# Adaptive-norm state-space block with chunked scan and a sign-weight feed-forward layer

A Trainium2 kernel in raw Bass, and a series of changes to it. Each change is traced through the code, then its result is given.

The kernel has a prologue, a main part and a tail. The prologue normalises `x` into the float32r pair `h_hi` and `h_lo`, forms the modulation vectors and the gate, and computes softplus step sizes and chunked decay sums on two blocks `pb` of 128 batch-and-head rows, which go to DRAM scratch. The main part walks `Step(gp, b)` over group pairs and batches, with four chunks of 128 tokens and four slots per chunk; the tail projects the result and applies the feed-forward layer. Each engine runs its own queue inside a block, and semaphores order the queues: in the prologue `a_v`, `a_act` and `a_pool` number the decay work of DVE, the scalar engine and Pool, while `mod_pe`, `wt_pe`, `w_act` and `w_pool` pace the `wm`, `wraw` and `wst` slots and the PSUM banks.

## The inputs

The reference program's inputs, by name, type and shape:

~~~text
L0_attn_input_: float32 [4, 512, 512]
L0_attn_in_proj_w: float32 [3136, 512]
L0_attn_conv1d_weight: float32 [2048, 1, 4]
L0_attn_conv1d_bias: float32 [2048]
L0_attn_z_bias: float32 [1024]
L0_attn_D: float32 [64]
L0_attn_out_proj_w: float32 [512, 1024]
L0_ffn_weight: float32 [512, 512]
L0_ffn_bias: float32 [512]
L0_c: float32 [4, 512]
L0_wmod: float32 [512, 3072]
~~~

## The kernel

This version passes the check below. Parts that the changes do not touch are left out, as marked.

~~~python
from contextlib import ExitStack
import concourse.bass as bass
from concourse import mybir
F32 = mybir.dt.float32
F32R = mybir.dt.float32r
ALU = mybir.AluOpType
ACT = mybir.ActivationFunctionType
P = 128
NB, L, D = 4, 512, 512
DI, NG, NS, NH = 1024, 8, 64, 64
HD = DI // NH
HG = NH // NG
KC = D // P
Q = 128
NC = L // Q
GP = NG // 2
NT = 6
KS = 4
BIG = 16384.0
DT_MAX = 87.0
EPS = 1e-5
R_MASK, R_NEG, R_POS, R_ALL = 0, 64, 80, 96
GROUPS = [[0, 1], [2, 3]] + [[m] for m in range(4, 18)]
FS = [1, 3, 6, 9, 12, 15]
W_SLOT = [6, 7, 10, 11, 14, 15, 18, 19, 22, 23, 26, 27]
PREP = 1
class Step:
    def __init__(self, gp, b):
        self.gp, self.b = gp, b
    def n(self, per_step, off):
        return self.gp * (4 * per_step) + (per_step * self.b + off)
    def next(self):
        return Step(self.gp, self.b + 1) if self.b < 3 else Step(self.gp + 1, 0)
    def prev(self):
        return Step(self.gp, self.b - 1) if self.b else Step(self.gp - 1, 3)
    @property
    def par(self):
        return self.b % 2
# ... lines 39 to 43 left out
def adaln_kernel(nc, x, w_in, conv_w, conv_b, z_bias, d_skip, w_out, w_ffn, b_ffn, cond, w_mod, out):
    with ExitStack() as ctx:
        s = Shared()
        def sb(name, shape, dt=F32):
            return ctx.enter_context(nc.sbuf_tensor(name, shape, dt))
        s.bank = [ctx.enter_context(nc.psum_tensor(f"bank{i}", [P, 512], F32)) for i in range(8)]
# ... lines 50 to 52 left out
        s.y_d = nc.dram_tensor("y_scratch", (NG * P, NB * L), F32).ap()
        s.ea_d = nc.dram_tensor("ea_scratch", (NB * NH, L), F32).ap()
        s.dd_d = nc.dram_tensor("dd_scratch", (NB * NH, L), F32).ap()
        s.a_d = nc.dram_tensor("a_scratch", (2, NB * NH, L), F32).ap()
        s.na_d = nc.dram_tensor("na_scratch", (2, NB * NH, L), F32).ap()
        s.cd_d = nc.dram_tensor("cd_scratch", (NH, NB * NC), F32).ap()
        s.g_d = nc.dram_tensor("gate_scratch", (2, NB, D), F32).ap()
        with ExitStack() as main_ctx:
            def sbm(name, shape, dt=F32):
                return main_ctx.enter_context(nc.sbuf_tensor(name, shape, dt))
            s.h_hi = sbm("h_hi", [P, NB, KC, L], F32R)
            s.h_lo = sbm("h_lo", [P, NB, KC, L], F32R)
            s.w_hi = sbm("w_hi", [P, NT, KC, P], F32R)
            s.w_lo = sbm("w_lo", [P, NT, KC, P], F32R)
            s.R = sbm("R", [R_ALL, 2, 2, HG * Q], F32R)
            s.Lm = sbm("Lm", [R_ALL, 2, 2, Q], F32R)
# ... lines 69 to 79 left out
def prologue(nc, s, x, w_in, conv_w, conv_b, z_bias, d_skip, cond, w_mod):
    with ExitStack() as ctx:
        def sb(name, shape, dt=F32):
            return ctx.enter_context(nc.sbuf_tensor("p_" + name, shape, dt))
        def sem(name):
            return ctx.enter_context(nc.semaphore("p_" + name))
        scT = sb("scT", [P, KC, NB])
        wm = sb("wm", [P, 2, KC, D])
        xt, xn = sb("xt", [P, 4, D]), sb("xn", [P, 2, D])
        st, mv, rstd = sb("st", [P, 2, 6]), sb("mv", [P, 2, 2]), sb("rstd", [P, 2, 2])
        half, minus_one = sb("half", [P, 1]), sb("minus_one", [P, 1])
        hf = sb("hf", [P, 2, L])
        stage = sb("stage", [R_ALL, HG * Q])
        lstage = sb("lstage", [R_ALL, Q])
        wa_hi, wa_lo = sb("wa_hi", [P, KC, 192], F32R), sb("wa_lo", [P, KC, 192], F32R)
        wraw, wst = sb("wraw", [P, 2, D]), sb("wst", [P, 2, 2 * P])
        rows, rabs, rsg = sb("rows", [NB, 2, D]), sb("rabs", [NB, 2, D]), sb("rsg", [NB, 2, D])
        c4, th4, sc4 = rsg[:, 0, :], rabs[:, 0, :], rabs[:, 1, :]
        chunk_on = sb("chunk_on", [P, L])
        dcol, dhalf = sb("dcol", [P, 1]), sb("dhalf", [P, 1])
        R_, E_, DEN, SV, TT_, PL, DT, TMP = [sb(f"a{i}", [P, 2, L]) for i in range(8)]
        cde = sb("cde", [P, 2, NC])
        wa_raw = TMP[0:NH, 0, :]
        d_c, d_wa, d_small, d_scr, d_gate = sem("d_c"), sem("d_wa"), sem("d_small"), sem("d_scr"), sem("d_gate")
        d_x, d_wm, d_w = [sem(f"d_x{i}") for i in range(4)], [sem(f"d_wm{i}") for i in range(2)], [sem(f"d_w{i}") for i in range(2)]
        konst, kcopy = sem("konst"), sem("kcopy")
        sc_ready, sct_pe, sct_ready = sem("sc_ready"), sem("sct_pe"), sem("sct_ready")
        th_ready, mod_pe, mod_ready = sem("th_ready"), sem("mod_pe"), sem("mod_ready")
        gate_abs, gate_v, gate_ready = sem("gate_abs"), sem("gate_v"), sem("gate_ready")
        ln_bn, ln_st, ln_eps, ln_rs, ln_n = sem("ln_bn"), sem("ln_st"), sem("ln_eps"), sem("ln_rs"), sem("ln_n")
        t_pe, h_hi, h_act = sem("t_pe"), sem("h_hi"), sem("h_act")
        h_lo = [sem("h_lo_pool"), sem("h_lo_dve")]
        wa_pe, wa_act, wa_dve, dh_ready = sem("wa_pe"), sem("wa_act"), sem("wa_dve"), sem("dh_ready")
        wt_pe, w_act, w_pool = sem("wt_pe"), sem("w_act"), sem("w_pool")
        a_pe, a_act, a_v, a_pool, we_pe, we_ev = sem("a_pe"), sem("a_act"), sem("a_v"), sem("a_pool"), sem("we_pe"), sem("we_ev")
        N_SMALL = 10 + 2
        A_DT, A_SUM, A_END, A_DD, A_LO, A_ALL = 14, 16, 17, 18, 19, 19
        B_ABS, B_EXP, B_HI, B_EA, B_CD, B_WE, B_NEG, B_ALL = 1, 2, 3, 4, 5, 6, 7, 7
        SEC = [1, 0, 4, 3, 2, 5]
        MOD, DTB, GATE, WB, WE = (s.bank[6], s.bank[2]), s.bank[0:2], s.bank[3:5], s.bank[5:7], (s.bank[7], s.bank[0])
        block = ctx.enter_context(nc.Block())
        @block.sync
        def _(sp):
            wmv = w_mod.rearrange("(k p) n -> p k n", p=P)
            xv = x.rearrange("b (t p) d -> (b t) p d", p=P)
            def load_x(i):
                if i >= 4:
                    sp.wait_ge(ln_n, i - 3)
                sp.dma_start(xt[:, i % 4, :], xv[i]).then_inc(d_x[i % 4], 16)
            def load_section(n):
                if n >= 2:
                    sp.wait_ge(mod_pe, n - 1)
                sp.dma_start(wm[:, n % 2, :, :], wmv[:, :, SEC[n] * D:(SEC[n] + 1) * D]).then_inc(d_wm[n % 2], 16)
            def load_weights(t):
                if t >= 2:
                    sp.wait_ge(wt_pe, 2 * (t - 2) + 2)
                sp.dma_start(wraw[:, t % 2, :], w_in[tile_rows(0, t):tile_rows(0, t) + P, :]).then_inc(d_w[t % 2], 16)
            sp.dma_start(c4, cond).then_inc(d_c, 16)
            load_section(0)
            load_x(0)
            load_x(1)
            load_section(1)
            load_x(2)
            load_x(3)
            sp.dma_start(wa_raw, w_in[2 * DI + 2 * NG * NS:, :]).then_inc(d_wa, 16)
            for i in range(4, 16):
                load_x(i)
            load_section(2)
            load_section(3)
            for t in range(NT):
                load_weights(t)
            load_section(4)
            load_section(5)
            for pb in range(2):
                rows2 = slice(pb * P, pb * P + P)
                sp.wait_ge(a_v, A_ALL * pb + A_DD)
                sp.dma_start(s.dd_d[rows2, :], DEN[:, pb, :]).then_inc(d_scr, 16)
                sp.wait_ge(a_v, A_ALL * pb + A_LO)
                sp.dma_start(s.a_d[0, rows2, :], E_[:, pb, :]).then_inc(d_scr, 16)
                sp.dma_start(s.a_d[1, rows2, :], SV[:, pb, :]).then_inc(d_scr, 16)
                sp.wait_ge(a_act, B_ALL * pb + B_NEG)
                sp.dma_start(s.na_d[0, rows2, :], R_[:, pb, :]).then_inc(d_scr, 16)
                sp.wait_ge(a_pool, 4 * pb + 4)
                sp.dma_start(s.na_d[1, rows2, :], DT[:, pb, :]).then_inc(d_scr, 16)
                sp.dma_start(s.ea_d[rows2, :], TT_[:, pb, :]).then_inc(d_scr, 16)
                for q in range(2):
                    b = 2 * pb + q
                    with nc.allow_non_contiguous_dma(reason="a few decays per head"):
                        sp.dma_start(s.cd_d[:, b * NC:(b + 1) * NC], cde[64 * q:64 * q + 64, pb, :]).then_inc(d_scr, 16)
            sp.wait_ge(gate_ready, 2)
            sp.dma_start(s.g_d.rearrange("g b d -> b g d"), rows[:, :, :]).then_inc(d_gate, 16)
            sp.wait_ge(d_scr, 16 * 16)
            sp.wait_ge(d_gate, 16)
        @block.gpsimd
        def _(pool):
            pool.memset(half[:, :], -0.5)
            pool.memset(minus_one[:, :], -1.0).then_inc(konst, 1)
            pool.wait_ge(konst, 1)
            pool.memset(s.ident[:, :], 0.0).then_inc(konst, 1)
            pool.wait_ge(konst, 2)
            pool.affine_select(out=s.ident[:, :], in_=s.ident[:, :], compare_op=ALU.not_equal, fill=1.0,
                               base=0, pattern=[[-1, P]], channel_multiplier=1).then_inc(konst, 1)
            pool.wait_ge(konst, 3)
            pool.memset(wa_hi[:, :, :].bitcast(F32), 0.0).then_inc(konst, 1)
            pool.wait_ge(konst, 4)
            pool.memset(wa_lo[:, :, :].bitcast(F32), 0.0).then_inc(konst, 1)
            def low_part(n):
                b, k = n // KC, n % KC
                pool.wait_ge(h_act, n + 1)
                pool.tensor_tensor(s.h_lo[:, b, k, :], hf[:, n % 2, :], s.h_hi[:, b, k, :].bitcast(F32),
                                   ALU.subtract).then_inc(h_lo[0], 1)
            def decay_constants():
                pool.memset(s.tri[:, :], 0.125).then_inc(konst, 1)
                pool.wait_ge(konst, 6)
                pool.memset(stage[:, :], 0.0).then_inc(konst, 1)
                pool.wait_ge(konst, 7)
                pool.memset(lstage[0:64, :], 0.0).then_inc(konst, 1)
                pool.wait_ge(konst, 8)
                pool.memset(lstage[64:96, :], 1.0).then_inc(konst, 1)
                pool.wait_ge(konst, 9)
                pool.memset(chunk_on[:, :], 1.0).then_inc(konst, 1)
                pool.wait_ge(konst, 10)
                pool.affine_select(out=s.tri[:, :], in_=s.tri[:, :], compare_op=ALU.is_ge, fill=0.0,
                                   base=0, pattern=[[1, P]], channel_multiplier=-1).then_inc(konst, 1)
                mrow = stage[0:64, :].rearrange("p (h s) -> p h s", h=HG)
                pool.wait_ge(konst, 11)
                pool.affine_select(out=mrow, in_=mrow, compare_op=ALU.is_ge, fill=-BIG,
                                   base=0, pattern=[[0, HG], [1, Q]], channel_multiplier=-2).then_inc(konst, 1)
                lrow = lstage[0:64, :].rearrange("p (z r) -> p z r", r=2)
                pool.wait_ge(konst, 12)
                pool.affine_select(out=lrow, in_=lrow, compare_op=ALU.not_equal, fill=1.0,
                                   base=0, pattern=[[-1, Q // 2], [0, 2]], channel_multiplier=1).then_inc(konst, 1)
                drow = stage[64:80, :].rearrange("p (h s) -> p h s", h=HG)
                pool.wait_ge(konst, 13)
                pool.affine_select(out=drow, in_=drow, compare_op=ALU.not_equal, fill=1.0,
                                   base=0, pattern=[[-1, HG], [0, Q]], channel_multiplier=1).then_inc(konst, 1)
                pool.wait_ge(konst, 14)
                pool.affine_select(out=drow, in_=drow, compare_op=ALU.not_equal, fill=1.0,
                                   base=-HG, pattern=[[-1, HG], [0, Q]], channel_multiplier=1).then_inc(konst, 1)
                cmv = chunk_on[:, :].rearrange("p (c q) -> p c q", q=Q)
                pool.wait_ge(konst, 15)
                pool.affine_select(out=cmv, in_=cmv, compare_op=ALU.not_equal, fill=0.0,
                                   base=0, pattern=[[0, NC], [1, Q]], channel_multiplier=0).then_inc(konst, 1)
            for i in range(16 + 5):
                if i < 16:
                    pool.wait_ge(ln_st, i + 1)
                    if i >= 2:
                        pool.wait_ge(ln_n, i - 1)
                    pool.tensor_scalar(rstd[:, i % 2, 0:1], mv[:, i % 2, 1:2], EPS, None, ALU.add).then_inc(ln_eps, 1)
                    pool.wait_ge(ln_eps, i + 1)
                    pool.tensor_tensor(rstd[:, i % 2, 1:2], rstd[:, i % 2, 0:1], half[:, :], ALU.pow).then_inc(ln_rs, 1)
                if i >= 5 and i % 2 == 1:
                    low_part(i - 5)
            pool.wait_ge(konst, 5)
            decay_constants()
            def reciprocals(pb):
                for x_in, x_out, ready in ((DEN, TMP, 2), (DT, DEN, A_DT)):
                    pool.wait_ge(a_v, A_ALL * pb + ready)
                    pool.tensor_tensor(x_out[:, pb, :], x_in[:, pb, :], minus_one[:, 0:1].broadcast_to([P, L]),
                                       ALU.pow).then_inc(a_pool, 1)
            def scale(pb):
                pool.wait_ge(a_act, B_ALL * pb + B_EA)
                pool.tensor_scalar(TT_[:, pb, :], TT_[:, pb, :], 0.125, None, ALU.mult).then_inc(a_pool, 1)
                pool.wait_ge(a_v, A_ALL * pb + A_LO)
                pool.tensor_scalar(DT[:, pb, :], SV[:, pb, :], -1.0, None, ALU.mult).then_inc(a_pool, 1)
            def weights(n):
                t, w = n // 2, slice(2 * (n % 2), 2 * (n % 2) + 2)
                pool.wait_ge(w_act, n + 1)
                pool.tensor_tensor(s.w_lo[:, t, w, :], wst[:, n % 2, :].rearrange("p (k r) -> p k r", k=2),
                                   s.w_hi[:, t, w, :].bitcast(F32), ALU.subtract).then_inc(w_pool, 1)
            for pb in range(2):
                reciprocals(pb)
                for n in range(NT * pb, NT * pb + NT):
                    weights(n)
                scale(pb)
            pool.wait_ge(d_small, 16 * N_SMALL)
        @block.vector
        def _(dve):
            dve.wait_ge(d_c, 16)
            dve.wait_ge(th_ready, 1)
            dve.scalar_tensor_tensor(out=sc4, in0=th4, scalar=1.0, in1=c4,
                                     op0=ALU.add, op1=ALU.mult).then_inc(sc_ready, 1)
            dve.wait_ge(sct_pe, 1)
            dve.tensor_scalar(scT[:, :, :], s.bank[4][:, 0:KC * NB].rearrange("p (k b) -> p k b", k=KC),
                              0.5, None, ALU.mult).then_inc(sct_ready, 1)
            def modulation(n):
                dve.wait_ge(mod_pe, n // 2 * 2 + 2)
                dve.tensor_scalar(s.mod_t[:, n, :, :],
                                  MOD[n // 2][:, n * KC * NB:(n + 1) * KC * NB].rearrange("p (k b) -> p k b", k=KC),
                                  1.0 - n % 2, None, ALU.add).then_inc(mod_ready, 1)
            def statistics(i):
                dve.wait_ge(d_x[i % 4], 16 * (i // 4 + 1))
# ... lines 272 to 283 left out
            def low_part(n):
                b, k = n // KC, n % KC
                dve.wait_ge(h_act, n + 1)
                dve.tensor_tensor(s.h_lo[:, b, k, :], hf[:, n % 2, :], s.h_hi[:, b, k, :].bitcast(F32),
                                  ALU.subtract).then_inc(h_lo[1], 1)
# ... lines 289 to 302 left out
            dve.wait_ge(d_small, 16 * N_SMALL)
            dve.tensor_scalar(dhalf[:, :], dcol[:, :], 0.5, None, ALU.mult).then_inc(dh_ready, 1)
            count = [0]
            def link(ins):
                count[0] += 1
                ins.then_inc(a_v, 1)
                dve.wait_ge(a_v, count[0])
            for pb in range(2):
                r, e, den, sv, tt, pl, dt, tmp = (t[:, pb, :] for t in (R_, E_, DEN, SV, TT_, PL, DT, TMP))
                dve.wait_ge(a_pe, pb + 1)
                link(dve.tensor_scalar(r, DTB[pb][:, :], 0.0, None, ALU.max))
                dve.wait_ge(a_act, B_ALL * pb + B_EXP)
                link(dve.tensor_scalar(den, e, 2.0, None, ALU.add))
                dve.wait_ge(a_pool, 4 * pb + 1)
                link(dve.tensor_tensor(sv, e, TMP[:, pb, :], ALU.mult))
                link(dve.tensor_tensor(tt, sv, sv, ALU.mult))
                link(dve.tensor_scalar(pl, tt, 1.0 / 17, None, ALU.mult))
                for k in (15, 13, 11, 9, 7, 5, 3):
                    link(dve.scalar_tensor_tensor(out=pl, in0=pl, scalar=1.0 / k, in1=tt, op0=ALU.add, op1=ALU.mult))
                link(dve.scalar_tensor_tensor(out=pl, in0=pl, scalar=1.0, in1=sv, op0=ALU.add, op1=ALU.mult))
                link(dve.scalar_tensor_tensor(out=dt, in0=pl, scalar=2.0, in1=r, op0=ALU.mult, op1=ALU.add))
                link(dve.tensor_scalar(tmp, dt, DT_MAX, -1.0, ALU.min, ALU.mult))
                dve.wait_ge(konst, 16)
                link(dve.tensor_tensor_scan(out=pl, data0=chunk_on[:, :], data1=tmp, initial=0.0,
                                            op0=ALU.mult, op1=ALU.add))
                assert count[0] == A_ALL * pb + A_SUM
                plv = pl.rearrange("p (c q) -> p c q", q=Q)
                link(dve.tensor_tensor(tmp.rearrange("p (c q) -> p c q", q=Q),
                                       plv[:, :, Q - 1:Q].broadcast_to([P, NC, Q]), plv, ALU.subtract))
                dve.wait_ge(dh_ready, 1)
                dve.wait_ge(a_pool, 4 * pb + 2)
                link(dve.tensor_scalar(den, den, dhalf[:, 0:1], None, ALU.mult))
                dve.wait_ge(a_act, B_ALL * pb + B_HI)
                link(dve.tensor_tensor(sv, pl, e, ALU.subtract))
                assert count[0] == A_ALL * pb + A_LO
            modulation(2)
            modulation(3)
            dve.wait_ge(gate_abs, 2)
            for n in range(2):
                dve.tensor_scalar(rsg[:, n, :], GATE[n][0:NB, :], 0.0, 2.0, ALU.is_ge, ALU.mult).then_inc(gate_v, 1)
            dve.wait_ge(gate_v, 2)
            dve.tensor_scalar(rsg[:, :, :], rsg[:, :, :], -1.0, None, ALU.add).then_inc(gate_v, 1)
            dve.tensor_scalar(rabs[:, 0, :], rabs[:, 0, :], 0.25, 0.5, ALU.max, ALU.mult).then_inc(gate_v, 1)
            dve.tensor_scalar(rabs[:, 1, :], rabs[:, 1, :], 0.25, None, ALU.max).then_inc(gate_v, 1)
            dve.wait_ge(gate_v, 5)
            for n in range(2):
                dve.tensor_tensor(rows[:, n, :], rsg[:, n, :], rabs[:, n, :], ALU.mult).then_inc(gate_ready, 1)
        @block.scalar
        def _(act):
# ... lines 352 to 355 left out
            act.wait_ge(d_c, 16)
            act.activation(th4, c4, ACT.Tanh, scale=0.5).then_inc(th_ready, 1)
            with nc.allow_non_contiguous_dma(reason="small vectors laid out by partition"):
                for t in range(4):
# ... lines 360 to 372 left out
            def make_h(n):
                b, k = n // KC, n % KC
                act.wait_ge(t_pe, 4 * b + 4)
                scale, bias = s.mod_t[:, 0, k, b:b + 1], s.mod_t[:, 1, k, b:b + 1]
                act.activation(s.h_hi[:, b, k, :], s.bank[4 * (b % 2) + k][:, :], ACT.Identity, scale=scale, bias=bias).then_inc(h_hi, 1)
                if n >= 2:
                    act.wait_ge(h_lo[n % 2], n // 2)
                act.activation(hf[:, n % 2, :], s.bank[4 * (b % 2) + k][:, :], ACT.Identity, scale=scale, bias=bias).then_inc(h_act, 1)
            def softplus_inputs(pb):
                act.wait_ge(a_v, A_ALL * pb + 1)
                act.activation(E_[:, pb, :], DTB[pb][:, :], ACT.Abs).then_inc(a_act, 1)
                act.wait_ge(a_act, B_ALL * pb + B_ABS)
                act.activation(E_[:, pb, :], E_[:, pb, :], ACT.Exp, scale=-1.0).then_inc(a_act, 1)
            def decays(pb):
                act.wait_ge(a_v, A_ALL * pb + A_SUM)
                act.activation(E_[:, pb, :].bitcast(F32R), PL[:, pb, :], ACT.Copy).then_inc(a_act, 1)
                act.activation(TT_[:, pb, :], PL[:, pb, :], ACT.Exp).then_inc(a_act, 1)
                act.activation(cde[:, pb, :], PL[:, pb, :].rearrange("p (c q) -> p c q", q=Q)[:, :, Q - 1], ACT.Exp)\
                   .then_inc(a_act, 1)
                act.wait_ge(a_v, A_ALL * pb + A_END)
                act.activation(TMP[:, pb, :], TMP[:, pb, :], ACT.Exp).then_inc(a_act, 1)
                act.wait_ge(a_act, B_ALL * pb + B_HI)
                act.activation(R_[:, pb, :], E_[:, pb, :], ACT.Copy, scale=-1.0).then_inc(a_act, 1)
            def end_decays(pb):
                act.wait_ge(we_pe, pb + 1)
                for c in range(NC):
                    act.activation(s.wend[:, :, 2 * pb:2 * pb + 2, c, :],
                                   WE[pb][:, c * P:(c + 1) * P].rearrange("p (q g h) -> p g q h", q=2, g=GP),
                                   ACT.Copy).then_inc(we_ev, 1)
            def weights(n):
                t, hh = n // 2, n % 2
                act.wait_ge(wt_pe, n + 1)
                act.activation(s.w_hi[:, t, 2 * hh:2 * hh + 2, :],
                               WB[hh][:, 0:2 * P].rearrange("p (k r) -> p k r", k=2), ACT.Copy)
                if n >= 2:
                    act.wait_ge(w_pool, n - 1)
                act.activation(wst[:, hh, :], WB[hh][:, 0:2 * P], ACT.Copy).then_inc(w_act, 1)
            for n in range(16):
                make_h(n)
            softplus_inputs(0)
            act.wait_ge(konst, 16)
            for i in range(4):
                act.activation(s.R[:, i // 2, i % 2, :], stage[:, :], ACT.Copy).then_inc(kcopy, 1)
                act.activation(s.Lm[:, i // 2, i % 2, :], lstage[:, :], ACT.Copy).then_inc(kcopy, 1)
            for n in range(NT):
                weights(n)
            decays(0)
            softplus_inputs(1)
            for n in range(NT, 2 * NT):
                weights(n)
            decays(1)
            end_decays(0)
            end_decays(1)
            for n in range(2):
                act.wait_ge(mod_pe, 5 + n)
                act.activation(rabs[:, n, :], GATE[n][0:NB, :], ACT.Abs).then_inc(gate_abs, 1)
        @block.tensor
        def _(pe):
            pe.wait_ge(sc_ready, 1)
            pe.wait_ge(konst, 3)
            for k in range(KC):
                ins = pe.transpose(s.bank[4][:, k * NB:(k + 1) * NB], sc4[:, k * P:(k + 1) * P], s.ident[0:NB, 0:NB])
            ins.then_inc(sct_pe, 1)
            def section(n):
                pe.wait_ge(d_wm[n % 2], 16 * (n // 2 + 1))
                if n >= 2:
                    pe.wait_ge(mod_ready, 2)
                for m in range(KC):
                    for k in range(KC):
                        ins = pe.matmul(MOD[n // 2][:, (n * KC + m) * NB:(n * KC + m + 1) * NB],
                                        wm[:, n % 2, k, m * P:(m + 1) * P], scT[:, k, :],
                                        start=(k == 0), stop=(k == KC - 1))
                ins.then_inc(mod_pe, 1)
            def turn(i):
                b = i // 4
                pe.wait_ge(ln_n, i + 1)
                if i == 4:
                    pe.wait_ge(mod_ready, 2)
                    pe.wait_ge(wa_dve, 1)
                if b >= 2 and i % 4 == 0:
                    pe.wait_ge(h_act, 4 * (b - 1))
                for k in range(KC):
                    ins = pe.transpose(s.bank[4 * (b % 2) + k][:, (i % 4) * P:(i % 4 + 1) * P], xn[:, i % 2, k * P:(k + 1) * P],
                                       s.ident[:, :])
                ins.then_inc(t_pe, 1)
            def dt_inputs(pb):
                pe.wait_ge(wa_dve, 1)
                for i in range(2):
                    pe.wait_ge(h_lo[i], 4 * pb + 4)
                n = 0
                for q in range(2):
                    b, w = 2 * pb + q, slice(64 - 64 * q, 192 - 64 * q)
                    for k in range(KC):
                        for wt, h in ((wa_hi, s.h_hi), (wa_hi, s.h_lo), (wa_lo, s.h_hi)):
                            ins = pe.matmul(DTB[pb][:, :], wt[:, k, w], h[:, b, k, :],
                                            start=(n == 0), stop=(n == 23))
                            n += 1
                ins.then_inc(a_pe, 1)
            def end_decays(pb):
                pe.wait_ge(a_act, B_ALL * pb + B_WE)
                for c in range(NC):
                    ins = pe.transpose(WE[pb][:, c * P:(c + 1) * P], TMP[:, pb, c * P:(c + 1) * P], s.ident[:, :])
                ins.then_inc(we_pe, 1)
            pe.wait_ge(d_wa, 16)
            for k in range(KC):
                ins = pe.transpose(s.bank[5][:, k * NH:(k + 1) * NH], wa_raw[:, k * P:(k + 1) * P],
                                   s.ident[0:NH, 0:NH])
            ins.then_inc(wa_pe, 1)
            for i in range(4):
                turn(i)
            pe.wait_ge(sct_ready, 1)
            section(0)
            section(1)
            for i in range(4, 16):
                turn(i)
            pe.wait_ge(h_act, 12)
            dt_inputs(0)
            section(2)
            section(3)
            dt_inputs(1)
            pe.wait_ge(h_act, 16)
            for n in range(2 * NT):
                t, hh = n // 2, n % 2
                pe.wait_ge(d_w[t % 2], 16 * (t // 2 + 1))
                if n >= 2:
                    pe.wait_ge(w_act, n - 1)
                for k in range(2):
                    ins = pe.transpose(WB[hh][:, k * P:(k + 1) * P],
                                       wraw[:, t % 2, (2 * hh + k) * P:(2 * hh + k + 1) * P], s.ident[:, :])
                ins.then_inc(wt_pe, 1)
            for n in range(2):
                pe.wait_ge(d_wm[n], 48)
                for k in range(KC):
                    ins = pe.matmul(GATE[n][0:NB, :], scT[:, k, :], wm[:, n, k, :],
                                    start=(k == 0), stop=(k == KC - 1))
                ins.then_inc(mod_pe, 1)
            for pb in range(2):
                end_decays(pb)
def halves_before(b, k):
    return sum(slot < 16 * (b - 2) + k for slot in W_SLOT)
def main_part(nc, s, w_in):
    with ExitStack() as ctx:
        def sb(name, shape, dt=F32):
            return ctx.enter_context(nc.sbuf_tensor("m_" + name, shape, dt))
        def sem(name):
            return ctx.enter_context(nc.semaphore("m_" + name))
# ... lines 519 to 527 left out
        E, M = sb("E", [P, 4, 4 * Q]), sb("M", [P, 4, 4 * Q])
# ... lines 529 to 535 left out
        A, DB, YB, GB, SB = s.bank[0:2], s.bank[2:4], s.bank[4:6], s.bank[6], s.bank[7]
# ... lines 537 to 556 left out
        def last(st):
            return isinstance(st.gp, int) and st.gp == GP - 1
        def ahead(st):
            return not (last(st) and st.b == 3)
        def nxt(st, c, by=1):
            return (st, c + by) if c + by < NC else (st.next(), c + by - NC)
        def tok(c):
            return slice(c * Q, (c + 1) * Q)
        @block.sync
        def _(sp):
            a_v = s.a_d.rearrange("r (b g q h) t -> r b g q h t", b=NB, g=GP, q=2)
            na_v = s.na_d.rearrange("r (b g q h) t -> r b g q h t", b=NB, g=GP, q=2)
            ea_v = s.ea_d.rearrange("(b g q h) t -> b g q h t", b=NB, g=GP, q=2)
# ... lines 570 to 572 left out
            def load_decays(st, c):
                for h in range(HG):
                    sp.dma_start(s.R[R_POS + h:R_ALL:HG, c % 2, :, h * Q:(h + 1) * Q].bitcast(F32),
                                 a_v[:, st.b, st.gp, :, h, tok(c)]).then_inc(rl_ready[c % 2], 16)
                for r in range(2):
                    sp.dma_start(s.Lm[R_NEG + r * HG:R_NEG + (r + 1) * HG, c % 2, :, :].bitcast(F32),
                                 na_v[r, st.b, st.gp, :, :, tok(c)].rearrange("q h t -> h q t"))\
                      .then_inc(rl_ready[c % 2], 16)
            def load_scales(st):
                for q in range(2):
                    for dst, src in ((ea, ea_v), (dd, dd_v)):
                        for_heads = src[st.b, st.gp, q].unsqueeze(1).broadcast_to([HG, HD, L])
                        sp.dma_start(dst[:, st.par, q, :], for_heads).then_inc(eb_ready[st.par], 16)
            def load_weights(gp, t):
                for_pair = w_rows(gp, t)
                sp.dma_start(wraw[:, t % 2, :], for_pair).then_inc(wraw_ready[t % 2], 16)
# ... lines 589 to 593 left out
            def step(st):
                for c in range(NC):
# ... lines 596 to 605 left out
                    if not last(st):
                        if st.b == 1 and c == 2:
                            wait(sp, w_pe, st.gp * 12)
                            load_weights(st.gp + 1, 0)
                            load_weights(st.gp + 1, 1)
                        if (st.b, c) in ((2, 2), (2, 3), (3, 0), (3, 1)):
                            t = 4 * (st.b - 2) + c
                            sp.wait_ge(w_pe, st.gp * 12 + (2 * t - 2))
                            load_weights(st.gp + 1, t)
            def store(st):
                sp.wait_ge(y_out, st.n(1, 1))
                sp.dma_start(y_v[st.gp][:, :, st.b * L:(st.b + 1) * L], t1[:, :, :]).then_inc(y_stored, 16)
            for q in range(2):
                sp.dma_start(cd[64 * q:64 * q + 64, :, :, :],
                             cd_v[q].unsqueeze(0).broadcast_to([NS, GP, HG, NB * NC])).then_inc(cd_ready, 16)
            load_decays(Step(0, 0), 0)
            load_decays(Step(0, 0), 1)
# ... lines 623 to 627 left out
        def _(pe):
# ... lines 629 to 642 left out
            def decays(st, c, sl):
                q, hh = sl // 2, sl % 2
                if sl == 0:
                    pe.wait_ge(rl_ready[c % 2], st.n(2 * 160, (c // 2 + 1) * 160))
                wait(pe, exp_done, st.n(16, 4 * c + sl - 1))
                pe.matmul(DB[sl % 2][:, :], s.Lm[:, c % 2, q, :], s.R[:, c % 2, q, hh * 512:(hh + 1) * 512],
                          start=True, stop=True).then_inc(d_done, 1)
            def prepare(st, c):
# ... lines 651 to 657 left out
                if c < 3:
                    wait(pe, s_new, st.n(3, c))
                    pe.transpose(SB[:, 0:P], Bt[:, st.par, tok(c)], s.ident[:, :]).then_inc(bt_done, 1)
            def weights(gp, n):
                t, hh = n // 2, n % 2
                if hh == 0:
                    pe.wait_ge(wraw_ready[t % 2], gp * 48 + 16 * (t // 2 + 1))
                for k in range(2):
                    ins = pe.transpose(SB[:, 256 + k * P:256 + (k + 1) * P],
                                       wraw[:, t % 2, (2 * hh + k) * P:(2 * hh + k + 1) * P], s.ident[:, :])
                ins.then_inc(w_pe, 1)
            def step(st):
                nx = st.next()
                for k in range(16):
# ... lines 672 to 708 left out
                    if halves_before(st.b, k + 1) > n and not last(st):
                        pe.wait_ge(bt_read, st.n(3, bt_count(c, sl)))
                        wait(pe, s_new, st.n(3, min(c + 1, 3)))
                        wait(pe, w_copied, st.gp * 12 + n)
                        weights(st.gp, n)
            def bt_count(c, sl):
                own = min(c + 1, 3) if sl < PREP else min(c + 2, 3)
                return 4 if c == 3 and sl >= PREP else own
# ... lines 717 to 723 left out
        def _(act):
            def linear(st, t):
# ... lines 726 to 728 left out
                o = t * (KS + 1)
                scale, bias = (gcs[:, o + KS - 1:o + KS], gcs[:, o + KS:o + KS + 1]) if t < 4 else (1.0, gcs[:, 16 + t:17 + t])
                act.activation(cv[:, t % 2, :], A[t % 2][:, :], ACT.Identity, scale=scale, bias=bias).then_inc(lin_done, 1)
            def tanh(st, t):
                if t < 4:
                    act.wait_ge(conv_done, st.n(4, t + 1))
                else:
                    act.wait_ge(lin_done, st.n(6, t + 1))
                act.activation(th[:, t % 2, :], cv[:, t % 2, :], ACT.Tanh, scale=0.5).then_inc(tanh_done, 1)
            def exponent(st, c, sl):
                act.wait_ge(d_done, st.n(16, 4 * c + sl + 1))
# ... lines 740 to 752 left out
            def step(st):
                nx = st.next()
                for k in range(16):
                    c, sl = k // 4, k % 4
                    stn, cn = nxt(st, c)
                    if ahead(st) or c < 3:
                        exponent(stn, cn, sl)
                    for t in range(NT):
                        if FS[t] + 1 == k and ahead(st):
                            tanh(nx, t)
                        if FS[t] + 1 == k + 16 and not first(st):
                            tanh(st, t)
                    for t in range(NT):
                        if FS[t] == k and ahead(st):
                            linear(nx, t)
# ... lines 768 to 787 left out
        def _(dve):
# ... lines 789 to 813 left out
            def causal(st, c):
                dve.wait_ge(xp_done, st.n(4, c + 1))
                wait(dve, m_done, st.n(16, 4 * c))
                dve.tensor_tensor(Gm[:, :, :], GB[:, 256:512].rearrange("p (q s) -> p q s", q=2),
                                  s.tri[:, :].unsqueeze(1).broadcast_to([P, 2, Q]), ALU.mult).then_inc(gm_done, 1)
            def mix(st, c, sl):
                dve.wait_ge(exp_done, st.n(16, 4 * c + sl + 1))
                dve.wait_ge(gm_done, st.n(4, c + 1))
                wait(dve, yd_done, st.n(16, 4 * c + sl - 3))
                dve.tensor_tensor(M[:, sl, :].rearrange("p (h s) -> p h s", h=4),
                                  E[:, sl, :].rearrange("p (h s) -> p h s", h=4),
                                  Gm[:, sl // 2, :].unsqueeze(1).broadcast_to([P, 4, Q]), ALU.mult).then_inc(m_done, 1)
            def collect(st, c):
                dve.wait_ge(yd_done, st.n(16, 4 * c + 4))
# ... lines 828 to 944 left out
def tail_part(nc, s, x, w_out, w_ffn, b_ffn, out):
    with ExitStack() as ctx:
        def sb(name, shape, dt=F32):
            return ctx.enter_context(nc.sbuf_tensor("t_" + name, shape, dt))
        def sem(name):
            return ctx.enter_context(nc.semaphore("t_" + name))
        KI, TT = DI // P, L // P
# ... lines 952 to 969 left out
        OB, TB, FB, WB = s.bank[0:2], s.bank[2:4], s.bank[4:6], s.bank[6:8]
# ... lines 971 to 981 left out
        NW = 8 + 4
# ... lines 983 to 990 left out
        def is_last(st):
            return isinstance(st.gp, int) and st.gp == NB - 1 and st.b == TT - 1
# ... lines 993 to 1034 left out
        def _(act):
            for b in range(NB):
                act.dma_start(ga[:, b, :], s.g_d[0, b:b + 1, :].broadcast_to([P, D])).then_inc(d_g, 16)
                act.dma_start(gb[:, b, :], s.g_d[1, b:b + 1, :].broadcast_to([P, D])).then_inc(d_g, 16)
            act.dma_start(bias[:, :], b_ffn.rearrange("(o n) -> o n", o=1).broadcast_to([P, D])).then_inc(d_g, 16)
            def split(st):
                act.wait_ge(d_y[st.b], st.gp * 16 + 16)
                wait(act, op_done, st.n(1, -1))
                act.activation(y_hi[:, st.b % 2, :, :], yt[:, st.b, :, :], ACT.Copy).then_inc(yhi_done, 1)
            def step(st):
                act.wait_ge(ylo_done, st.n(1, 1))
                if two_more(st):
                    split(st.next().next())
                act.wait_ge(w_act, NW)
                act.wait_ge(tr_done, st.n(1, 1))
                wait(act, hlo_done, st.n(1, -1))
                for k in range(KC):
                    ins = act.activation(hf[:, st.b % 2, k, :], TB[st.b % 2][:, k * P:(k + 1) * P], ACT.Identity,
                                         scale=s.mod_t[:, 2, k, st.gp].unsqueeze(1), bias=s.mod_t[:, 3, k, st.gp].unsqueeze(1))
                ins.then_inc(hf_done, 1)
            for n in range(8):
                r, hh = n // 2, n % 2
                act.wait_ge(w_pe, n + 1)
                act.activation(wo_hi[:, 4 * hh:4 * hh + 4, r * P:(r + 1) * P],
                               WB[hh][:, :].rearrange("p (k e) -> p k e", k=4), ACT.Copy).then_inc(w_act, 1)
            split(Step(0, 0))
            split(Step(0, 1))
            for r in range(4):
                act.wait_ge(w_pe, 8 + r + 1)
                act.activation(absw[:, :, r * P:(r + 1) * P], WB[r % 2][:, :].rearrange("p (k e) -> p k e", k=4),
                               ACT.Abs).then_inc(w_act, 1)
            run(act, step)
        @block.gpsimd
        def _(pool):
            pool.memset(ones[:, :], 1.0).then_inc(konst, 1)
            pool.memset(half[:, :], -0.5).then_inc(konst, 1)
            pool.memset(eps[:, :], EPS).then_inc(konst, 1)
            def split(st):
                pool.wait_ge(yhi_done, st.n(1, 1))
                pool.tensor_tensor(y_lo[:, st.b % 2, :, :], yt[:, st.b, :, :], y_hi[:, st.b % 2, :, :].bitcast(F32),
                                   ALU.subtract).then_inc(ylo_done, 1)
            def step(st):
                pool.wait_ge(st_done, st.n(1, 1))
                pool.tensor_tensor(rstd[:, st.b % 2, 0:1], mv[:, st.b % 2, 1:2], eps[:, :], ALU.add).then_inc(eps_done, 1)
                pool.wait_ge(eps_done, st.n(1, 1))
                pool.tensor_tensor(rstd[:, st.b % 2, 1:2], rstd[:, st.b % 2, 0:1], half[:, :], ALU.pow).then_inc(rs_done, 1)
                if two_more(st):
                    split(st.next().next())
                pool.wait_ge(g_done, 2)
                pool.wait_ge(x2_done, st.n(1, 1))
                wait(pool, o_done, st.n(1, -1))
                pool.tensor_tensor(f1[:, st.b % 2, :], x2[:, st.b, :], gbias[:, st.gp, :], ALU.add).then_inc(res_done, 1)
            pool.wait_ge(konst, 3)
            split(Step(0, 0))
            split(Step(0, 1))
            pool.wait_ge(d_g, 16 * 9)
            pool.wait_ge(al_done, 1)
            pool.tensor_tensor(gsc[:, :, :], gb[:, :, :], alpha[:, :].unsqueeze(1).broadcast_to([P, NB, D]),
                               ALU.mult).then_inc(g_done, 1)
            pool.tensor_tensor(gbias[:, :, :], gb[:, :, :], bias[:, :].unsqueeze(1).broadcast_to([P, NB, D]),
                               ALU.mult).then_inc(g_done, 1)
            pool.wait_ge(g_done, 2)
            run(pool, step)
        @block.vector
        def _(dve):
# ... lines 1100 to 1149 left out
            for r in range(4):
# ... lines 1151 to 1154 left out
                dve.tensor_scalar(sign[:, :, r * P:(r + 1) * P], sgt[:, :].rearrange("p (k e) -> p k e", k=4),
                                  -1.0, None, ALU.add).then_inc(w_dve, 1)
            dve.wait_ge(al_pe, 1)
            dve.tensor_scalar(alpha[:, :], FB[0][:, :], 1.0 / D, None, ALU.mult).then_inc(al_done, 1)
            dve.wait_ge(g_done, 2)
            run(dve, step)
# ... lines 1161 to 1174 left out
            def turn(st):
                i = st.b % 2
                pe.wait_ge(xn_done, st.n(1, 1))
                wait(pe, hf_done, st.n(1, -1))
                for k in range(KC):
                    ins = pe.transpose(TB[i][:, k * P:(k + 1) * P], xn[:, i, k * P:(k + 1) * P], s.ident[:, :])
                ins.then_inc(tr_done, 1)
# ... lines 1182 to 1218 left out
_INS = ['L0_attn_input_', 'L0_attn_in_proj_w', 'L0_attn_conv1d_weight', 'L0_attn_conv1d_bias', 'L0_attn_z_bias',
        'L0_attn_D', 'L0_attn_out_proj_w', 'L0_ffn_weight', 'L0_ffn_bias', 'L0_c', 'L0_wmod']
_OUTS = [((NB, L, D), 'float32')]
def kernel(**inputs):
# ... lines 1223 to 1228 left out
    for name in _INS:
        a = _np.ascontiguousarray(inputs[name])
        arrays[f"in_{name}_dram"] = a
        args[name] = nc.dram_tensor(f"in_{name}_dram", a.shape, _mybir.dt.from_np(a.dtype), kind="ExternalInput").ap()
    for i, (shape, dtype) in enumerate(_OUTS):
        dt = _mybir.dt.from_np(_np.dtype(dtype))
        out = nc.dram_tensor(f"out_{i}_dram", shape, dt, kind="ExternalOutput").ap()
# ... lines 1236 to 1242 left out
~~~

## The check

Each version is built for the chip and then run in the instruction-level simulator with its race detector on. The run must end, and the outputs must be finite and agree with the reference within bounds. A version can fail by a data race (a PSUM bank conflict among them), a semaphore race, a deadlock, NaN or inf, wrong values, a read of memory that it has not written, or a refusal by the build. The simulator fills memory that was never written with NaN and refuses most reads of bytes that still belong to an earlier tile.

## Change 1, to the kernel above

~~~diff
--- before.py
+++ after.py
@@ -87,7 +87,7 @@
         wm = sb("wm", [P, 2, KC, D])
         xt, xn = sb("xt", [P, 4, D]), sb("xn", [P, 2, D])
         st, mv, rstd = sb("st", [P, 2, 6]), sb("mv", [P, 2, 2]), sb("rstd", [P, 2, 2])
-        half, minus_one = sb("half", [P, 1]), sb("minus_one", [P, 1])
+        half = sb("half", [P, 1])
         hf = sb("hf", [P, 2, L])
         stage = sb("stage", [R_ALL, HG * Q])
         lstage = sb("lstage", [R_ALL, Q])
@@ -113,7 +113,7 @@
         wt_pe, w_act, w_pool = sem("wt_pe"), sem("w_act"), sem("w_pool")
         a_pe, a_act, a_v, a_pool, we_pe, we_ev = sem("a_pe"), sem("a_act"), sem("a_v"), sem("a_pool"), sem("we_pe"), sem("we_ev")
         N_SMALL = 10 + 2
-        A_DT, A_SUM, A_END, A_DD, A_LO, A_ALL = 14, 16, 17, 18, 19, 19
+        A_SUM, A_END, A_DD, A_LO, A_ALL = 17, 18, 20, 21, 21
         B_ABS, B_EXP, B_HI, B_EA, B_CD, B_WE, B_NEG, B_ALL = 1, 2, 3, 4, 5, 6, 7, 7
         SEC = [1, 0, 4, 3, 2, 5]
         MOD, DTB, GATE, WB, WE = (s.bank[6], s.bank[2]), s.bank[0:2], s.bank[3:5], s.bank[5:7], (s.bank[7], s.bank[0])
@@ -159,7 +159,7 @@
                 sp.dma_start(s.a_d[1, rows2, :], SV[:, pb, :]).then_inc(d_scr, 16)
                 sp.wait_ge(a_act, B_ALL * pb + B_NEG)
                 sp.dma_start(s.na_d[0, rows2, :], R_[:, pb, :]).then_inc(d_scr, 16)
-                sp.wait_ge(a_pool, 4 * pb + 4)
+                sp.wait_ge(a_pool, 2 * pb + 2)
                 sp.dma_start(s.na_d[1, rows2, :], DT[:, pb, :]).then_inc(d_scr, 16)
                 sp.dma_start(s.ea_d[rows2, :], TT_[:, pb, :]).then_inc(d_scr, 16)
                 for q in range(2):
@@ -172,8 +172,7 @@
             sp.wait_ge(d_gate, 16)
         @block.gpsimd
         def _(pool):
-            pool.memset(half[:, :], -0.5)
-            pool.memset(minus_one[:, :], -1.0).then_inc(konst, 1)
+            pool.memset(half[:, :], -0.5).then_inc(konst, 1)
             pool.wait_ge(konst, 1)
             pool.memset(s.ident[:, :], 0.0).then_inc(konst, 1)
             pool.wait_ge(konst, 2)
@@ -232,11 +231,6 @@
                     low_part(i - 5)
             pool.wait_ge(konst, 5)
             decay_constants()
-            def reciprocals(pb):
-                for x_in, x_out, ready in ((DEN, TMP, 2), (DT, DEN, A_DT)):
-                    pool.wait_ge(a_v, A_ALL * pb + ready)
-                    pool.tensor_tensor(x_out[:, pb, :], x_in[:, pb, :], minus_one[:, 0:1].broadcast_to([P, L]),
-                                       ALU.pow).then_inc(a_pool, 1)
             def scale(pb):
                 pool.wait_ge(a_act, B_ALL * pb + B_EA)
                 pool.tensor_scalar(TT_[:, pb, :], TT_[:, pb, :], 0.125, None, ALU.mult).then_inc(a_pool, 1)
@@ -248,7 +242,6 @@
                 pool.tensor_tensor(s.w_lo[:, t, w, :], wst[:, n % 2, :].rearrange("p (k r) -> p k r", k=2),
                                    s.w_hi[:, t, w, :].bitcast(F32), ALU.subtract).then_inc(w_pool, 1)
             for pb in range(2):
-                reciprocals(pb)
                 for n in range(NT * pb, NT * pb + NT):
                     weights(n)
                 scale(pb)
@@ -313,8 +306,8 @@
                 link(dve.tensor_scalar(r, DTB[pb][:, :], 0.0, None, ALU.max))
                 dve.wait_ge(a_act, B_ALL * pb + B_EXP)
                 link(dve.tensor_scalar(den, e, 2.0, None, ALU.add))
-                dve.wait_ge(a_pool, 4 * pb + 1)
-                link(dve.tensor_tensor(sv, e, TMP[:, pb, :], ALU.mult))
+                link(dve.reciprocal(tmp, den))
+                link(dve.tensor_tensor(sv, e, tmp, ALU.mult))
                 link(dve.tensor_tensor(tt, sv, sv, ALU.mult))
                 link(dve.tensor_scalar(pl, tt, 1.0 / 17, None, ALU.mult))
                 for k in (15, 13, 11, 9, 7, 5, 3):
@@ -329,8 +322,8 @@
                 plv = pl.rearrange("p (c q) -> p c q", q=Q)
                 link(dve.tensor_tensor(tmp.rearrange("p (c q) -> p c q", q=Q),
                                        plv[:, :, Q - 1:Q].broadcast_to([P, NC, Q]), plv, ALU.subtract))
+                link(dve.reciprocal(den, dt))
                 dve.wait_ge(dh_ready, 1)
-                dve.wait_ge(a_pool, 4 * pb + 2)
                 link(dve.tensor_scalar(den, den, dhalf[:, 0:1], None, ALU.mult))
                 dve.wait_ge(a_act, B_ALL * pb + B_HI)
                 link(dve.tensor_tensor(sv, pl, e, ALU.subtract))
@@ -473,6 +466,9 @@
                 for c in range(NC):
                     ins = pe.transpose(WE[pb][:, c * P:(c + 1) * P], TMP[:, pb, c * P:(c + 1) * P], s.ident[:, :])
                 ins.then_inc(we_pe, 1)
+            pe.wait_ge(sct_ready, 1)
+            section(0)
+            section(1)
             pe.wait_ge(d_wa, 16)
             for k in range(KC):
                 ins = pe.transpose(s.bank[5][:, k * NH:(k + 1) * NH], wa_raw[:, k * P:(k + 1) * P],
@@ -480,9 +476,6 @@
             ins.then_inc(wa_pe, 1)
             for i in range(4):
                 turn(i)
-            pe.wait_ge(sct_ready, 1)
-            section(0)
-            section(1)
             for i in range(4, 16):
                 turn(i)
             pe.wait_ge(h_act, 12)
~~~

The change computes both reciprocals with `dve.reciprocal` instead of Pool's `pow`, renumbers the `A_*` marks and the `a_pool` wait, and moves `section(0)` and `section(1)` ahead of the `wa_raw` transposes on the tensor queue. Two things are to be checked: whether every `a_v` and `a_pool` threshold names the instruction its waiter needs, and whether `section(0)` and `section(1)` wait on nothing that later tensor work must produce.

Each `link` adds 1 to `a_v`. Per `pb` the chain from `r` to the negated `tmp` is 16 links, with `dve.reciprocal(tmp, den)` as the third. The scan is 17, the end difference 18, `dve.reciprocal(den, dt)` 19, the `dhalf` product 20 and `sv` 21, so `A_SUM`, `A_END`, `A_DD` and `A_LO` name the right links. Pool adds to `a_pool` only in `scale`, twice per `pb`, and `2 * pb + 2` names its write of `DT`. That write waits for `A_LO`, after link 19 has read `dt`. Link 3 overwrites `wa_raw` in `TMP`, but link 1 waits for `a_pe`, which `dt_inputs(0)` gives behind the `wa_raw` transposes. The Trainium skill's TensorE page states that matmuls complete in program order.

`section(0)` and `section(1)` wait for `sct_ready` and for 16 in `d_wm[0]` and `d_wm[1]`. `sct_ready` follows `sct_pe`, whose transposes remain ahead of them, and both loads are issued on the sync queue without a wait. Bank 6, which they write, is next written by `turn(4)`, after `mod_ready` reaches 2.

Verdict: it passes the check.

Result: the version passed the check.

## Change 2, to the kernel above

~~~diff
--- before.py
+++ after.py
@@ -144,12 +144,12 @@
             sp.dma_start(wa_raw, w_in[2 * DI + 2 * NG * NS:, :]).then_inc(d_wa, 16)
             for i in range(4, 16):
                 load_x(i)
-            load_section(2)
-            load_section(3)
-            for t in range(NT):
+            load_weights(0)
+            load_weights(1)
+            for n in range(2, 6):
+                load_section(n)
+            for t in range(2, NT):
                 load_weights(t)
-            load_section(4)
-            load_section(5)
             for pb in range(2):
                 rows2 = slice(pb * P, pb * P + P)
                 sp.wait_ge(a_v, A_ALL * pb + A_DD)
@@ -232,26 +232,20 @@
                     low_part(i - 5)
             pool.wait_ge(konst, 5)
             decay_constants()
-            def reciprocals(pb):
-                for x_in, x_out, ready in ((DEN, TMP, 2), (DT, DEN, A_DT)):
-                    pool.wait_ge(a_v, A_ALL * pb + ready)
-                    pool.tensor_tensor(x_out[:, pb, :], x_in[:, pb, :], minus_one[:, 0:1].broadcast_to([P, L]),
-                                       ALU.pow).then_inc(a_pool, 1)
-            def scale(pb):
-                pool.wait_ge(a_act, B_ALL * pb + B_EA)
-                pool.tensor_scalar(TT_[:, pb, :], TT_[:, pb, :], 0.125, None, ALU.mult).then_inc(a_pool, 1)
-                pool.wait_ge(a_v, A_ALL * pb + A_LO)
-                pool.tensor_scalar(DT[:, pb, :], SV[:, pb, :], -1.0, None, ALU.mult).then_inc(a_pool, 1)
-            def weights(n):
+            for n in range(2 * NT):
                 t, w = n // 2, slice(2 * (n % 2), 2 * (n % 2) + 2)
                 pool.wait_ge(w_act, n + 1)
                 pool.tensor_tensor(s.w_lo[:, t, w, :], wst[:, n % 2, :].rearrange("p (k r) -> p k r", k=2),
                                    s.w_hi[:, t, w, :].bitcast(F32), ALU.subtract).then_inc(w_pool, 1)
             for pb in range(2):
-                reciprocals(pb)
-                for n in range(NT * pb, NT * pb + NT):
-                    weights(n)
-                scale(pb)
+                for n, (x_in, x_out, ready) in enumerate(((DEN, TMP, 2), (DT, DEN, A_DT))):
+                    pool.wait_ge(a_v, A_ALL * pb + ready)
+                    pool.tensor_tensor(x_out[:, pb, :], x_in[:, pb, :], minus_one[:, 0:1].broadcast_to([P, L]),
+                                       ALU.pow).then_inc(a_pool, 1)
+                pool.wait_ge(a_act, B_ALL * pb + B_EA)
+                pool.tensor_scalar(TT_[:, pb, :], TT_[:, pb, :], 0.125, None, ALU.mult).then_inc(a_pool, 1)
+                pool.wait_ge(a_v, A_ALL * pb + A_LO)
+                pool.tensor_scalar(DT[:, pb, :], SV[:, pb, :], -1.0, None, ALU.mult).then_inc(a_pool, 1)
             pool.wait_ge(d_small, 16 * N_SMALL)
         @block.vector
         def _(dve):
@@ -414,14 +408,12 @@
             for i in range(4):
                 act.activation(s.R[:, i // 2, i % 2, :], stage[:, :], ACT.Copy).then_inc(kcopy, 1)
                 act.activation(s.Lm[:, i // 2, i % 2, :], lstage[:, :], ACT.Copy).then_inc(kcopy, 1)
-            for n in range(NT):
+            softplus_inputs(1)
+            for n in range(2 * NT):
                 weights(n)
             decays(0)
-            softplus_inputs(1)
-            for n in range(NT, 2 * NT):
-                weights(n)
+            end_decays(0)
             decays(1)
-            end_decays(0)
             end_decays(1)
             for n in range(2):
                 act.wait_ge(mod_pe, 5 + n)
@@ -491,6 +483,12 @@
             section(3)
             dt_inputs(1)
             pe.wait_ge(h_act, 16)
+            for n in range(2):
+                pe.wait_ge(d_wm[n], 48)
+                for k in range(KC):
+                    ins = pe.matmul(GATE[n][0:NB, :], scT[:, k, :], wm[:, n, k, :],
+                                    start=(k == 0), stop=(k == KC - 1))
+                ins.then_inc(mod_pe, 1)
             for n in range(2 * NT):
                 t, hh = n // 2, n % 2
                 pe.wait_ge(d_w[t % 2], 16 * (t // 2 + 1))
@@ -500,12 +498,6 @@
                     ins = pe.transpose(WB[hh][:, k * P:(k + 1) * P],
                                        wraw[:, t % 2, (2 * hh + k) * P:(2 * hh + k + 1) * P], s.ident[:, :])
                 ins.then_inc(wt_pe, 1)
-            for n in range(2):
-                pe.wait_ge(d_wm[n], 48)
-                for k in range(KC):
-                    ins = pe.matmul(GATE[n][0:NB, :], scT[:, k, :], wm[:, n, k, :],
-                                    start=(k == 0), stop=(k == KC - 1))
-                ins.then_inc(mod_pe, 1)
             for pb in range(2):
                 end_decays(pb)
 def halves_before(b, k):
~~~

The change reorders the prologue's weight and section loads, Pool's low parts and reciprocals, the scalar engine's `softplus_inputs(1)`, `weights` and `decays`, and the `GATE` matmuls. Two things are to be checked: whether the `a_v` count that `softplus_inputs(1)` awaits can be reached with `decays(0)` and Pool's reciprocals in their new places, and whether each `a_act` threshold still names the activation its waiter needs.

`softplus_inputs(1)` waits for `a_v` at `A_ALL * pb + 1`, which is 20, and now stands ahead of `decays(0)` and all twelve `weights` calls. On DVE the third link of `pb` 0 waits for `a_pool` 1, which Pool's first reciprocal, the `ALU.pow` from `DEN` into `TMP`, gives. Pool now has the twelve `s.w_lo` subtractions ahead of it, and the first of them waits for `w_act` 1. Only `weights(0)` gives that, behind `softplus_inputs(1)`.

So the scalar engine waits for `a_v` 20 with 2 there, DVE waits for `a_pool` 1 with 0 there, and Pool waits for `w_act` 1 with 0 there, which the scalar engine holds back. The tensor queue, after two groups of transposes into `WB`, also waits for `w_act` 1. The circle is closed.

The `a_act` numbering is a second fault. Link 19 waits for `B_HI`, 3, meant for the copy in `decays(0)`. Only 2 increments precede `softplus_inputs(1)`, which itself needs link 20. DVE stops at link 3, so this circle is never reached.

Verdict: it deadlocks.

Result: the version deadlocked.

~~~text
DeadlockException: Deadlock detected!
simulate(): machine quiescent with 45 timeline(s) still parked — deadlock:
  core 0 I-1000: parked on DeviceAcquire { device: Engine { engine: PE, component: WAIT_STAGE }, role: OTHER, parts: DeviceParts { mask: 65535, mode: 0 } }
  core 0 I-1002: parked on DeviceAcquire { device: Engine { engine: PE, component: WAIT_STAGE }, role: OTHER, parts: DeviceParts { mask: 65535, mode: 0 } }
  core 0 I-269: parked on SemWait { wait: SyncWait { sync_type: semaphore, id: 139, ant_name: Some("p_w_act"), wait_mode: sem_ge_imm, wait_value: Some(1), wait_reg: None }, receive_overhead_ns: 35 }
  core 0 I-271: parked on DeviceAcquire { device: Engine { engine: Pool, component: WAIT_STAGE }, role: OTHER, parts: DeviceParts { mask: 65535, mode: 0 } }
[cut]
~~~

## Change 3, on top of change 1

~~~diff
--- before.py
+++ after.py
@@ -159,7 +159,7 @@
                 sp.dma_start(s.a_d[1, rows2, :], SV[:, pb, :]).then_inc(d_scr, 16)
                 sp.wait_ge(a_act, B_ALL * pb + B_NEG)
                 sp.dma_start(s.na_d[0, rows2, :], R_[:, pb, :]).then_inc(d_scr, 16)
-                sp.wait_ge(a_pool, 2 * pb + 2)
+                sp.wait_ge(a_pool, 4 * pb + 4)
                 sp.dma_start(s.na_d[1, rows2, :], DT[:, pb, :]).then_inc(d_scr, 16)
                 sp.dma_start(s.ea_d[rows2, :], TT_[:, pb, :]).then_inc(d_scr, 16)
                 for q in range(2):
~~~

The change sets the sync queue's wait before the stores of `DT` and `TT_` to `4 * pb + 4` on `a_pool`. Two things are to be checked: whether Pool's increments of `a_pool` reach that threshold for each `pb`, and whether the threshold implies that `scale(pb)` has written `DT` and `TT_` before they are stored.

Pool adds to `a_pool` only inside `scale(pb)`: once after scaling `TT_` and once after writing `DT`. The loop `for pb in range(2)` calls it twice, so `a_pool` ends at 4. The sync queue now asks for 4 at `pb` 0 and for 8 at `pb` 1.

At `pb` 0 sync is held until `scale(1)` is done. That call needs `a_act` 11, `a_v` 42 and Pool's `weights` 6 to 11. Every load they rest on that the sync queue issues is ahead of its store loop, and no printed wait in the decay chain is on `d_scr`. So `a_pool` reaches 4 and the stores of `pb` 0 go out. At `pb` 1 the wait is for 8 with 4 there, and no instruction that adds to `a_pool` is left. Sync stops before the second stores of `DT` and `TT_`, and the run cannot end.

As for what the threshold implies, 4 means that all four Pool writes have completed, so the stores at `pb` 0 read finished rows. The fault is the unreachable count.

Verdict: it deadlocks.

Result: the version deadlocked.

~~~text
DeadlockException: Deadlock detected!
simulate(): machine quiescent with 5 timeline(s) still parked — deadlock:
  The program has branches, so an instruction said to be still to come may never run.
  Core 0: SP is stuck at I-122 (DMACopy, kernel.py:163): p_a_pool (Sem144) is 4 and must be >= 8. Everything found on this core that adds to it has run; PL I-298 (TensorScalarPtr, kernel.py:238) is the last in program order.
  Core 0: ACT is stuck at I-1048 (EventSemaphore, just before kernel.py:724): barrier_Pool_Activation_PE_DVE_SP_release (Sem97) is 0 and must be >= 1. PL I-1057 (EventSemaphore, just before kernel.py:891) would add 4, but comes 1 instruction after I-1056, where PL is stuck; 2 more instructions would add to it.
[cut]
~~~

## Change 4, on top of change 1

~~~diff
--- before.py
+++ after.py
@@ -407,14 +407,12 @@
             for i in range(4):
                 act.activation(s.R[:, i // 2, i % 2, :], stage[:, :], ACT.Copy).then_inc(kcopy, 1)
                 act.activation(s.Lm[:, i // 2, i % 2, :], lstage[:, :], ACT.Copy).then_inc(kcopy, 1)
-            for n in range(NT):
-                weights(n)
             decays(0)
             softplus_inputs(1)
-            for n in range(NT, 2 * NT):
+            for n in range(2 * NT):
                 weights(n)
+            end_decays(0)
             decays(1)
-            end_decays(0)
             end_decays(1)
             for n in range(2):
                 act.wait_ge(mod_pe, 5 + n)
~~~

The change runs `decays(0)` and `softplus_inputs(1)` before all twelve `weights` calls on the scalar queue, and `end_decays(0)` before `decays(1)`. Two things are to be checked: whether the `a_v` counts awaited by `decays(0)` and `softplus_inputs(1)` can be reached before any `weights` call has run, and whether `we_pe` can reach 1 for `end_decays(0)` without anything `decays(1)` produces.

`decays(0)` waits for `a_v` 17 and 18. DVE reaches link 18 on `a_pe` 1, `a_act` 2 from `softplus_inputs(0)`, and `konst` 16 from `decay_constants()`, which Pool runs before its low parts of the weights. Links 19 to 21 add waits on `dh_ready`, which DVE gives itself, and on `a_act` 3, the first activation of `decays(0)`. `softplus_inputs(1)` waits for `a_v` 22, whose link needs `a_pe` 2. `dt_inputs(1)` gives it ahead of the `WB` transposes, so no `weights` call is needed. `weights` adds nothing to `a_act`, so its numbers stay: 1 and 2, 3 to 7, 8 and 9, 10 to 14.

The `weights` calls need `wt_pe`, whose transposes wait for `h_act` 16 from the `make_h` calls ahead on the scalar queue, for their loads and for earlier `weights` calls, and from `weights(2)` on they need `w_pool`. Pool's `scale(0)` between its two groups waits for `a_act` 4 and `a_v` 21, both already reached.

For `we_pe` 1 the tensor queue runs the transposes, the `GATE` matmuls and its own `end_decays(0)`, which waits for `a_act` 6, the `TMP` exponential of `decays(0)`. Only its `end_decays(1)` waits for 13, from `decays(1)`, and `we_pe` is 1 by then.

Verdict: it passes the check.

Result: the version passed the check.
